# A change to a kernel

A Trainium2 kernel in Tile for eight cores. Each change is traced through the code before it is run; then its result is given, and at the end why.

## The inputs

From the reference program:

~~~python
kernel_name = 'mk_cond_resid_d4_seqx_r4_a94a6c'
~~~

The reference program's inputs, by name, type and shape, before any split over the cores:

~~~text
x: bfloat16 [4, 512, 256]
cond_8: bfloat16 [4, 8]
L0_cond_skill_gate: bfloat16 [8, 256, 1024]
L0_cond_skill_up: bfloat16 [8, 256, 1024]
L0_cond_skill_down: bfloat16 [8, 1024, 256]
L0_cond_shared_gate: bfloat16 [256, 1024]
L0_cond_shared_up: bfloat16 [256, 1024]
L0_cond_shared_down: bfloat16 [1024, 256]
L1_cond_W_up: bfloat16 [8, 512, 256]
L1_cond_b_up: bfloat16 [8, 512]
L1_cond_W_gate: bfloat16 [8, 512, 256]
L1_cond_b_gate: bfloat16 [8, 512]
L1_cond_W_down: bfloat16 [8, 256, 512]
L1_cond_b_down: bfloat16 [8, 256]
L2_cond_weight: bfloat16 [8, 256, 256]
L2_cond_mask: bfloat16 [256, 256]
L2_cond_bias: bfloat16 [256]
L3_cond_W_base: bfloat16 [256, 256]
L3_cond_b_base: bfloat16 [256]
L3_cond_As: bfloat16 [8, 16, 256]
L3_cond_Bs: bfloat16 [8, 256, 16]
~~~

## The kernel

This version passes the check below.

~~~python
import concourse.bass as bass
import concourse.tile as tile
from concourse import mybir
from concourse.libnrt import PhysicalAddress, get_dma_mask_from_physical, logical_to_physical_core_id
from concourse.masks import make_identity
BF16 = mybir.dt.bfloat16
F32 = mybir.dt.float32
U32 = mybir.dt.uint32
ACT = mybir.ActivationFunctionType
ALU = mybir.AluOpType
ENG = mybir.EngineType
P = 128
def input_shard_spec():
    return {
        "x": (("core_a", "core_b"), "hbm", None),
        "cond_8": (("core_a", "core_b"), None),
    }
def kernel(tc, ins, outs):
    nc = tc.nc
    out = outs[0]
    x = ins["x"]
    cond = ins["cond_8"]
    out_rows = out[:, :, :].rearrange("b (h t p) d -> t p (b h) d", h=2, t=2, p=P)
    with (
        tc.tile_pool(name="const", bufs=1) as cp,
        tc.tile_pool(name="wts", bufs=1) as wp,
        tc.tile_pool(name="work", bufs=4) as kp,
        tc.tile_pool(name="psgu", bufs=4, space=bass.MemoryType.PSUM) as pgu,
        tc.tile_pool(name="psacc", bufs=1, space=bass.MemoryType.PSUM) as pacc,
        tc.tile_pool(name="psmisc", bufs=3, space=bass.MemoryType.PSUM) as pm,
    ):
        every = [cp.tile([P, 8, 256], BF16, name=f"every{t}") for t in range(2)]
        mine = [cp.tile([P, 256], BF16, name=f"mine{t}") for t in range(2)]
        ident = cp.tile([P, P], BF16, name="ident")
        warm = cp.tile([P, P], BF16, name="warm")
        nc.vector.memset(warm[:], 0.0)
        make_identity(nc, ident[:])
        pick = cp.tile([P, 8], F32, name="pick")
        nc.gpsimd.memset(pick[:], 1.0)
        nc.gpsimd.affine_select(out=pick[:], in_=pick[:], compare_op=ALU.is_ge, fill=0.0, base=0, pattern=[[-16, 8]], channel_multiplier=1)
        nc.gpsimd.affine_select(out=pick[:], in_=pick[:], compare_op=ALU.is_ge, fill=0.0, base=15, pattern=[[16, 8]], channel_multiplier=-1)
        with tc.manual_schedule(engines={ENG.PE, ENG.DVE, ENG.Activation, ENG.SP}):
            xs = cp.tile([P, 2, 256], BF16, name="xs")
            nc.sync.dma_start(out=xs[:], in_=x[0, :, :].rearrange("(t p) d -> p t d", p=P))
            cbc = cp.tile([P, 8], BF16, name="cbc")
            def view(src, e):
                if e is None:
                    return src[:, :].rearrange("(k p) i -> p k i", p=P)
                return src[bass.ds(e, 1), :, :].rearrange("e (k p) i -> p (e k) i", p=P)
            def load(dst, a):
                nc.sync.dma_start(out=dst, in_=a)
            W = []
            for m in range(3):
                W.append((wp.tile([P, 2, 1024], BF16, name=f"wg{m}"), wp.tile([P, 2, 1024], BF16, name=f"wu{m}"), wp.tile([P, 8, 256], BF16, name=f"wd{m}")))
            def load_mlp(m, e, srcs, lo, hi):
                g, u, d = W[m]
                sg, su, sd = srcs
                load(g[:, :, lo * P:hi * P], view(sg, e)[:, :, lo * P:hi * P])
                load(u[:, :, lo * P:hi * P], view(su, e)[:, :, lo * P:hi * P])
                load(d[:, lo:hi], view(sd, e)[:, lo:hi])
            def load_gu(m, e, srcs, lo, hi):
                for j in range(2):
                    load(W[m][j][:, :, lo * P:hi * P], view(srcs[j], e)[:, :, lo * P:hi * P])
            shared = (ins["L0_cond_shared_gate"], ins["L0_cond_shared_up"], ins["L0_cond_shared_down"])
            skill = (ins["L0_cond_skill_gate"], ins["L0_cond_skill_up"], ins["L0_cond_skill_down"])
            load_gu(0, None, shared, 0, 2)
            load(cbc[:], cond[0:1, :].to_broadcast([P, 8]))
            load(W[0][2][:, 0:2], view(shared[2], None)[:, 0:2])
            for lo, hi in ((2, 5), (5, 8)):
                load_mlp(0, None, shared, lo, hi)
            dum = cp.tile([P, 2], F32, name="dum")
            nc.scalar.activation(out=dum[:], in_=warm[:, 0:2], func=ACT.Gelu_apprx_tanh)
            pw0 = pgu.tile([P, 2, 2, P], F32, name="gu")
            def warm_up(n):
                for _ in range(n):
                    nc.tensor.matmul(pw0[:, 0, 0], lhsT=warm[:], rhs=warm[:], start=True, stop=True)
            warm_up(18)
            xT = cp.tile([P, 2, 256], BF16, name="xT")
            for k in range(2):
                pt = pm.tile([P, 256], BF16, name="pm")
                for t in range(2):
                    nc.tensor.transpose(pt[:, t * P:(t + 1) * P], xs[:, t, k * P:(k + 1) * P], ident[:])
                if k == 0:
                    nc.vector.tensor_copy(out=xT[:, k], in_=pt[:])
                else:
                    nc.scalar.activation(out=xT[:, k], in_=pt[:], func=ACT.Copy)
            warm_up(3)
            cf = cp.tile([P, 8], F32, name="cf")
            nc.vector.tensor_copy(out=cf[:], in_=cbc[:])
            top = cp.tile([P, 8], F32, name="top")
            idx = cp.tile([P, 8], U32, name="idx")
            nc.vector.max(out=top[:], in_=cf[:])
            nc.vector.max_index(out=idx[:], in_max=top[:], in_values=cf[:])
            wx = cp.tile([P, 2], F32, name="wx")
            dl = cp.tile([P, 2], F32, name="dl")
            nc.vector.tensor_tensor(out=dl[:, 0:1], in0=top[:, 0:1], in1=top[:, 1:2], op=ALU.subtract)
            nc.scalar.activation(out=dl[:, 1:2], in_=dl[:, 0:1], func=ACT.Tanh, scale=0.5)
            nc.vector.tensor_scalar(out=wx[:, 0:1], in0=dl[:, 1:2], scalar1=0.5, scalar2=0.5, op0=ALU.mult, op1=ALU.add)
            nc.vector.tensor_scalar(out=wx[:, 1:2], in0=dl[:, 1:2], scalar1=-0.5, scalar2=0.5, op0=ALU.mult, op1=ALU.add)
            e1 = nc.sync.value_load(idx[0:1, 0:1], min_val=0, max_val=7)
            e2 = nc.sync.value_load(idx[0:1, 1:2], min_val=0, max_val=7)
            w2 = wp.tile([P, 8, 2, 256], BF16, name="w2")
            def load_w2(q):
                load(w2[:, 2 * q:2 * q + 2], ins["L2_cond_weight"][2 * q:2 * q + 2, :, :].rearrange("g (k p) t -> p g k t", p=P))
            load_gu(1, e1, skill, 0, 4)
            load(W[1][2][:], view(skill[2], e1))
            load_gu(1, e1, skill, 4, 8)
            load_w2(0)
            load_w2(1)
            load_gu(2, e2, skill, 0, 4)
            Bs = wp.tile([P, 2, 8, 16], BF16, name="Bs")
            for k in range(2):
                load(Bs[:, k], ins["L3_cond_Bs"][:, k * P:(k + 1) * P, :].rearrange("e p r -> p e r"))
            load(W[2][2][:, 0:4], view(skill[2], e2)[:, 0:4])
            wb = wp.tile([P, 2, 256], BF16, name="wb")
            load(wb[:], view(ins["L3_cond_W_base"], None))
            for k in range(2):
                nc.gpsimd.tensor_tensor(out=wb[:, k, k * P:(k + 1) * P], in0=wb[:, k, k * P:(k + 1) * P], in1=ident[:], op=ALU.add)
            As = wp.tile([P, 256], BF16, name="As")
            load(As[:], ins["L3_cond_As"][:, :, :].rearrange("e r c -> (e r) c"))
            load_w2(2)
            load_gu(2, e2, skill, 4, 6)
            load_w2(3)
            load_gu(2, e2, skill, 6, 8)
            for i in (4, 6):
                load(W[2][2][:, i:i + 2], view(skill[2], e2)[:, i:i + 2])
            wup = wp.tile([P, 4, 256], BF16, name="wup")
            load(wup[:], view(ins["L1_cond_W_up"], e1))
            mk = wp.tile([P, 2, 256], BF16, name="mk")
            load(mk[:], view(ins["L2_cond_mask"], None))
            brow = wp.tile([12, P], BF16, name="brow")
            load(brow[0:4, :], ins["L1_cond_b_up"][bass.ds(e1, 1), :].rearrange("e (k p) -> (e k) p", p=P))
            load(brow[4:8, :], ins["L1_cond_b_gate"][bass.ds(e1, 1), :].rearrange("e (k p) -> (e k) p", p=P))
            load(brow[8:10, :], ins["L1_cond_b_down"][bass.ds(e1, 1), :].rearrange("e (k p) -> (e k) p", p=P))
            load(brow[10:12, :], ins["L2_cond_bias"][:].rearrange("(k p) -> k p", p=P))
            wgt = wp.tile([P, 4, 256], BF16, name="wgt")
            load(wgt[:], view(ins["L1_cond_W_gate"], e1))
            wdn = wp.tile([P, 2, 512], BF16, name="wdn")
            load(wdn[:], view(ins["L1_cond_W_down"], e1))
            b3 = wp.tile([P, 256], BF16, name="b3")
            load(b3[:], ins["L3_cond_b_base"][:].rearrange("(o d) -> o d", o=1).to_broadcast([P, 256]))
            pid = nc.sync.partition_id()
            for t in range(2):
                nc.gpsimd.memset(every[t][:], 0.0)
            acc = pacc.tile([P, 2, 256], F32, name="acc")
            wsc = [None, wx[:, 0:1], wx[:, 1:2]]
            tiles = [(m, i) for m in range(3) for i in range(8)]
            def gate_up(m, i):
                ps = pgu.tile([P, 2, 256], F32, name="gu")
                for j in range(2):
                    for k in range(2):
                        nc.tensor.matmul(ps[:, j], lhsT=W[m][j][:, k, i * P:(i + 1) * P], rhs=xT[:, k], start=(k == 0), stop=(k == 1))
                ge = kp.tile([P, 256], F32, name="ge")
                nc.scalar.activation(out=ge[:], in_=ps[:, 0], func=ACT.Gelu_apprx_tanh)
                hd = kp.tile([P, 256], BF16, name="hd")
                if m == 0:
                    nc.vector.tensor_tensor(out=hd[:], in0=ge[:], in1=ps[:, 1], op=ALU.mult)
                else:
                    nc.vector.scalar_tensor_tensor(out=hd[:], in0=ge[:], scalar=wsc[m], in1=ps[:, 1], op0=ALU.mult, op1=ALU.mult)
                return m, i, hd
            def down(m, i, hd):
                for k in range(2):
                    nc.tensor.matmul(acc[:, k], lhsT=W[m][2][:, i, k * P:(k + 1) * P], rhs=hd[:],
                                     start=(m, i, k) == (0, 0, 0), stop=(m, i, k) == (2, 7, 1), skip_group_check=True)
            wacc = cp.tile([P, 2, 256], F32, name="wacc")
            wacp = cp.tile([P, 2, 256], F32, name="wacp")
            w2b = cp.tile([P, 2, 256], BF16, name="w2b")
            def w_dve(g):
                if g == 0:
                    nc.vector.tensor_scalar(out=wacc[:], in0=w2[:, g], scalar1=cf[:, g:g + 1], scalar2=None, op0=ALU.mult)
                else:
                    nc.vector.scalar_tensor_tensor(out=wacc[:], in0=w2[:, g], scalar=cf[:, g:g + 1], in1=wacc[:], op0=ALU.mult, op1=ALU.add)
            def w_pool(g):
                if g == 3:
                    nc.scalar.activation(out=wacp[:], in_=w2[:, g], func=ACT.Copy, scale=cf[:, g:g + 1])
                else:
                    wy = kp.tile([P, 2, 256], F32, name="wy", bufs=2)
                    nc.scalar.activation(out=wy[:], in_=w2[:, g], func=ACT.Copy, scale=cf[:, g:g + 1])
                    nc.gpsimd.tensor_tensor(out=wacp[:], in0=wacp[:], in1=wy[:], op=ALU.add)
            def w_merge():
                nc.gpsimd.tensor_tensor(out=wacc[:], in0=wacc[:], in1=wacp[:], op=ALU.add)
            def w_mask():
                nc.gpsimd.tensor_tensor(out=w2b[:], in0=wacc[:], in1=mk[:], op=ALU.mult)
            BsT = cp.tile([P, 256], BF16, name="BsT")
            P3 = cp.tile([P, 2, 256], BF16, name="P3")
            c2 = cp.tile([P, 1], F32, name="c2")
            cpick = cp.tile([P, 8], F32, name="cpick")
            def p3_scale():
                nc.vector.scalar_tensor_tensor(out=cpick[:], in0=cf[:], scalar=2.0, in1=pick[:], op0=ALU.mult, op1=ALU.mult, accum_out=c2[:])
            def p3_lora():
                pbs = pm.tile([P, 256], BF16, name="pm")
                for k in range(2):
                    nc.tensor.transpose(pbs[:, k * P:(k + 1) * P], Bs[:, k].rearrange("p e r -> p (e r)"), ident[:])
                nc.vector.tensor_scalar(out=BsT[:], in0=pbs[:], scalar1=c2[:], scalar2=None, op0=ALU.mult)
            def p3_half(c):
                pp = pm.tile([P, 256], F32, name="pm")
                for o in range(2):
                    nc.tensor.matmul(pp[:, o * P:(o + 1) * P], lhsT=wb[:, o, c * P:(c + 1) * P], rhs=ident[:], start=(o == 0), stop=False, skip_group_check=True)
                nc.tensor.matmul(pp[:], lhsT=As[:, c * P:(c + 1) * P], rhs=BsT[:], start=False, stop=True, skip_group_check=True)
                if c == 0:
                    nc.vector.tensor_copy(out=P3[:, c], in_=pp[:])
                else:
                    nc.scalar.activation(out=P3[:, c], in_=pp[:], func=ACT.Copy)
            A = cp.tile([P, 2, 256], BF16, name="A")
            def a_half(t):
                pa = pm.tile([P, 256], F32, name="pm")
                for o in range(2):
                    nc.tensor.matmul(pa[:], lhsT=w2b[:, o, t * P:(t + 1) * P], rhs=P3[:, o], start=(o == 0), stop=(o == 1))
                nc.vector.tensor_tensor(out=A[:, t], in0=pa[:], in1=P3[:, t], op=ALU.add)
            WA = cp.tile([P, 4, 256], BF16, name="WA")
            def wa_quarter(h):
                pw = pm.tile([P, 256], F32, name="pm")
                for k in range(2):
                    nc.tensor.matmul(pw[:], lhsT=wdn[:, k, h * P:(h + 1) * P], rhs=A[:, k], start=(k == 0), stop=(k == 1))
                nc.scalar.activation(out=WA[:, h], in_=pw[:], func=ACT.Copy)
            uT = cp.tile([P, 2, 512], BF16, name="uT")
            gT = cp.tile([P, 2, 512], BF16, name="gT")
            def flip(dst, src, k, pool=pm, name="pm"):
                pt = pool.tile([P, 512], BF16, name=name)
                for h in range(4):
                    nc.tensor.transpose(pt[:, h * P:(h + 1) * P], src[:, h, k * P:(k + 1) * P], ident[:])
                def evac(eng):
                    if eng is nc.vector:
                        eng.tensor_copy(out=dst[:, k], in_=pt[:])
                    else:
                        eng.activation(out=dst[:, k], in_=pt[:], func=ACT.Copy)
                return evac
            bcol = cp.tile([P, 12], F32, name="bcol")
            bb16 = cp.tile([P, 2], BF16, name="bb16")
            bias = cp.tile([P, 256], F32, name="bias")
            def bias_cols():
                pb = pm.tile([P, 256], BF16, name="pm")
                nc.tensor.transpose(pb[:, 0:12], brow[:], ident[0:12, 0:12])
                nc.vector.tensor_copy(out=bcol[:], in_=pb[:, 0:12])
                nc.vector.tensor_copy(out=bb16[:], in_=bcol[:, 10:12])
            def bias_row():
                pbi = pgu.tile([P, 256], F32, name="gu")
                for o in range(2):
                    nc.tensor.matmul(pbi[:], lhsT=bb16[:, o:o + 1].to_broadcast([P, P]), rhs=P3[:, o], start=(o == 0), stop=(o == 1))
                return pbi
            def bias_out(pbi):
                nc.vector.tensor_tensor(out=bias[:], in0=pbi[:], in1=b3[:], op=ALU.add)
            side = {
                (1, 4): [lambda: w_dve(0)], (1, 6): [lambda: w_dve(1)], (1, 7): [lambda: w_pool(3)],
                (2, 0): [lambda: w_dve(2), p3_scale], (2, 1): [p3_lora], (2, 2): [lambda: w_dve(4), lambda: w_pool(5)], (2, 3): [lambda: p3_half(0)],
                (2, 4): [lambda: w_pool(7)], (2, 5): [lambda: w_dve(6), w_merge, lambda: p3_half(1)],
            }
            pend = []
            for tile_ in tiles:
                pend.append(gate_up(*tile_))
                for f in side.get(tile_, []):
                    f()
                if len(pend) > 2:
                    down(*pend.pop(0))
            flip(uT, wup, 0)(nc.vector)
            flip(uT, wup, 1)(nc.scalar)
            nc.scalar.activation(out=dum[:], in_=warm[:, 0:2], func=ACT.Silu)
            down(*pend.pop(0))
            down(*pend.pop(0))
            x1 = cp.tile([P, 2, 2, P], BF16, name="x1")
            x1b = cp.tile([P, 2, 2, P], BF16, name="x1b")
            def x1_of(t):
                nc.vector.tensor_tensor(out=x1[:, t], in0=acc[:, :, t * P:(t + 1) * P], in1=xT[:, :, t * P:(t + 1) * P], op=ALU.add)
            def x1b_of(t):
                for k in range(2):
                    nc.gpsimd.tensor_tensor(out=x1b[:, t, k], in0=x1[:, t, k], in1=bcol[:, 8 + k:9 + k].to_broadcast([P, P]), op=ALU.add)
            x1_of(0)
            bias_cols()
            gt = [flip(gT, wgt, k, pgu, "gu") for k in range(2)]
            gt[0](nc.vector)
            x1_of(1)
            gt[1](nc.vector)
            w_mask()
            x1b_of(0)
            x1b_of(1)
            def proj(ww, t, hs, n):
                ps = pgu.tile([P, n, P], F32, name="gu")
                for a, h in enumerate(hs):
                    for k in range(2):
                        nc.tensor.matmul(ps[:, a], lhsT=ww[:, k, h * P:(h + 1) * P], rhs=x1[:, t, k], start=(k == 0), stop=(k == 1))
                return [(t, h, ps[:, a]) for a, h in enumerate(hs)]
            si = {}
            hid = {}
            def silu(todo):
                for t, h, ps in todo:
                    si[t, h] = kp.tile([P, P], F32, name="si")
                    nc.scalar.activation(out=si[t, h][:], in_=ps, func=ACT.Silu, bias=bcol[:, h:h + 1])
            def gated(todo):
                for t, h, ps in todo:
                    hid[t, h] = kp.tile([P, P], BF16, name="hh", bufs=8)
                    nc.vector.scalar_tensor_tensor(out=hid[t, h][:], in0=ps, scalar=bcol[:, 4 + h:5 + h], in1=si[t, h][:], op0=ALU.add, op1=ALU.mult)
            def final(t, cols):
                po = [pm.tile([P, 256], F32, name="pm") for _ in cols]
                for p, c in zip(po, cols):
                    for k in range(2):
                        nc.tensor.matmul(p[:, c], lhsT=x1b[:, t, k], rhs=A[:, k, c], start=(k == 0), stop=False)
                for p, c in zip(po, cols):
                    for h in range(4):
                        nc.tensor.matmul(p[:, c], lhsT=hid[t, h][:], rhs=WA[:, h, c], start=False, stop=(h == 3))
                    nc.vector.tensor_tensor(out=mine[t][:, c], in0=p[:, c], in1=bias[:, c], op=ALU.add)
            halves = [[slice(0, 256)], [slice(0, P), slice(P, 256)]]
            silu(proj(uT, 0, range(4), 4))
            a_half(0)
            a_half(1)
            todo = proj(gT, 0, range(4), 4)
            bias_out(bias_row())
            gated(todo)
            for h in range(4):
                wa_quarter(h)
            silu(proj(uT, 1, (0, 1), 2))
            gated(proj(gT, 1, (0,), 1))
            final(0, halves[0])
            silu(proj(uT, 1, (2, 3), 2))
            gated(proj(gT, 1, (1,), 1))
            gated(proj(gT, 1, (2, 3), 2))
            final(1, halves[1])
        groups = [(t, lo, hi) for t in range(2) for lo, hi in ((1, 4), (4, 8))]
        with tc.collective(replica_groups=[list(range(8))], shared_outs=[every[0][:], every[1][:]], sems=4) as cc:
            for arm in tc.SwitchCoreId([ENG.Pool], n=256):
                r = arm.logical % 8
                chip = [logical_to_physical_core_id(arm.logical - r + s, arm.node_id_4) for s in range(8)]
                root = PhysicalAddress.from_phys(chip[0], node_id=arm.node_id_4)
                masks = [get_dma_mask_from_physical(c, chip[0]) for c in chip]
                if r == 0:
                    cc.wait_entry_barrier(synchronizes=[every[0][:], every[1][:]])
                for n, (t, lo, hi) in enumerate(groups):
                    if lo <= r < hi:
                        for c in halves[t]:
                            cc.remote_dma(every[t][:, r, c], mine[t][:, c], remote_sem=cc.sems[n], pid=root.pnc, routing_id=root.rid, dma_engine_mask=masks[r])
                    elif r == 0:
                        cc.wait_inc(cc.sems[n], len(halves[t]) * sum(m.bit_count() for m in masks[lo:hi]), acquire=[every[t][:, lo:hi]])
        with tc.manual_schedule(engines={ENG.SP, ENG.Activation}):
            nc.scalar.dma_start(out=out_rows[0][:, 0], in_=mine[0][:])
            for n, (t, lo, hi) in enumerate(groups):
                if n == 2:
                    nc.sync.dma_start(out=out_rows[1][:, 0], in_=mine[1][:])
                nc.sync.dma_start(out=out_rows[t][:, lo:hi], in_=every[t][:, lo:hi], cond=pid == 0)
~~~

## The check

Each version is built for the chip and then run in the instruction-level simulator with its race detector on. The run must end, and the outputs must be finite and agree with the reference within bounds. A version can fail by a data race, a semaphore race, a deadlock, NaN or inf, wrong values, a read of memory that it has not written, or a refusal by the build. The simulator fills memory that was never written with NaN and refuses most reads of bytes that still belong to an earlier tile. Tile gives a tile its slot at its first write; tiles of one tag take their slots in the order in which the code first writes them, while other ready work may be reordered; a deadlock over slots is found when the kernel is built.

## Change 1, to the kernel above

~~~diff
--- before.py
+++ after.py
@@ -107,10 +107,14 @@
             load_gu(1, e1, skill, 4, 8)
             load_w2(0)
             load_w2(1)
+            brow = wp.tile([12, P], BF16, name="brow")
+            load(brow[0:4, :], ins["L1_cond_b_up"][bass.ds(e1, 1), :].rearrange("e (k p) -> (e k) p", p=P))
+            load(brow[4:8, :], ins["L1_cond_b_gate"][bass.ds(e1, 1), :].rearrange("e (k p) -> (e k) p", p=P))
             load_gu(2, e2, skill, 0, 4)
-            Bs = wp.tile([P, 2, 8, 16], BF16, name="Bs")
-            for k in range(2):
-                load(Bs[:, k], ins["L3_cond_Bs"][:, k * P:(k + 1) * P, :].rearrange("e p r -> p e r"))
+            load(brow[8:10, :], ins["L1_cond_b_down"][bass.ds(e1, 1), :].rearrange("e (k p) -> (e k) p", p=P))
+            load(brow[10:12, :], ins["L2_cond_bias"][:].rearrange("(k p) -> k p", p=P))
+            Bs = wp.tile([P, 8, 2, 16], BF16, name="Bs")
+            load(Bs[:].rearrange("p e j r -> p e (j r)"), ins["L3_cond_Bs"][:, :, :].rearrange("e (p j) r -> p e (j r)", j=2))
             load(W[2][2][:, 0:4], view(skill[2], e2)[:, 0:4])
             wb = wp.tile([P, 2, 256], BF16, name="wb")
             load(wb[:], view(ins["L3_cond_W_base"], None))
@@ -128,13 +132,9 @@
             load(wup[:], view(ins["L1_cond_W_up"], e1))
             mk = wp.tile([P, 2, 256], BF16, name="mk")
             load(mk[:], view(ins["L2_cond_mask"], None))
-            brow = wp.tile([12, P], BF16, name="brow")
-            load(brow[0:4, :], ins["L1_cond_b_up"][bass.ds(e1, 1), :].rearrange("e (k p) -> (e k) p", p=P))
-            load(brow[4:8, :], ins["L1_cond_b_gate"][bass.ds(e1, 1), :].rearrange("e (k p) -> (e k) p", p=P))
-            load(brow[8:10, :], ins["L1_cond_b_down"][bass.ds(e1, 1), :].rearrange("e (k p) -> (e k) p", p=P))
-            load(brow[10:12, :], ins["L2_cond_bias"][:].rearrange("(k p) -> k p", p=P))
             wgt = wp.tile([P, 4, 256], BF16, name="wgt")
-            load(wgt[:], view(ins["L1_cond_W_gate"], e1))
+            for h in range(2):
+                load(wgt[:, 2 * h:2 * h + 2], view(ins["L1_cond_W_gate"], e1)[:, 2 * h:2 * h + 2])
             wdn = wp.tile([P, 2, 512], BF16, name="wdn")
             load(wdn[:], view(ins["L1_cond_W_down"], e1))
             b3 = wp.tile([P, 256], BF16, name="b3")
@@ -189,9 +189,9 @@
                 nc.vector.scalar_tensor_tensor(out=cpick[:], in0=cf[:], scalar=2.0, in1=pick[:], op0=ALU.mult, op1=ALU.mult, accum_out=c2[:])
             def p3_lora():
                 pbs = pm.tile([P, 256], BF16, name="pm")
-                for k in range(2):
-                    nc.tensor.transpose(pbs[:, k * P:(k + 1) * P], Bs[:, k].rearrange("p e r -> p (e r)"), ident[:])
-                nc.vector.tensor_scalar(out=BsT[:], in0=pbs[:], scalar1=c2[:], scalar2=None, op0=ALU.mult)
+                for j in range(2):
+                    nc.tensor.transpose(pbs[:, j * P:(j + 1) * P], Bs[:, :, j], ident[:])
+                nc.vector.tensor_scalar(out=BsT[:], in0=pbs[:].rearrange("q (j p) -> q p j", j=2), scalar1=c2[:], scalar2=None, op0=ALU.mult)
             def p3_half(c):
                 pp = pm.tile([P, 256], F32, name="pm")
                 for o in range(2):
~~~

### Trace

1. The diff, hunk by hunk.
 - The `brow` tile and its first two loads move ahead of `load_gu(2, e2, skill, 0, 4)`, and its last two move directly after that call.
 - `Bs` goes from `[P, 2, 8, 16]` with two DMAs to `[P, 8, 2, 16]` with one DMA. The row split changes from `(k p)` to `(p j)`.
 - The old `brow` block is removed.
 - The `wgt` load splits into two DMAs of two k-blocks each.
 - `p3_lora` transposes `Bs[:, :, j]`, then reads `pbs` through `"q (j p) -> q p j"` into `BsT`.
 - Tag names, PSUM pools and semaphores stay as they were.

2. Does the moved `brow` use something not yet defined? It uses `e1`, and `e1 = nc.sync.value_load(idx[0:1, 0:1], ...)` stands before `load_gu(1, e1, ...)`, which precedes the new place. `wp` is already open. `load` and `bass` exist. The four loads write rows 0:4, 4:8, 8:10 and 10:12, which is all 12 rows. The only reader is `nc.tensor.transpose(pb[:, 0:12], brow[:], ident[0:12, 0:12])` in `bias_cols`, much later in the code. No row is left out, and the read is a tracked dependency on all four DMAs.

3. Does moving `brow` alter slot order or create a wait? `wp` has `bufs=1`, and `brow` is the only tile of its name, so no release is awaited. The SP queue takes these loads in code order. Their destinations have no earlier reader, so SP does not stop on PE, DVE or Activation because of them. No cycle can start here.

4. `Bs` space: 2*8*16*2 = 512 bytes per partition before, and 8*2*16*2 = 512 after. The sum does not change.

5. The new `Bs` DMA, by shape. The source `L3_cond_Bs` is indexed as [8, 256, 16] by the old slices (`k * P:(k + 1) * P` for k = 0, 1). `"e (p j) r -> p e (j r)"` with j=2 gives [128, 8, 32]. Strides: p steps 2*16 = 32 elements, e steps 4096. j steps 16 and r steps 1, so (j r) merges into a run of 32. Destination: `Bs[:].rearrange("p e j r -> p e (j r)")` is [128, 8, 32], with j stepping 16 and r stepping 1, also mergeable. Shapes agree, and the partition is dim 0 alone, as the Trainium skill's SBUF rule on operands demands. Each run is 64 bytes: slow, but legal. Elements written per partition: 8*32 = 256, the entire tile. No byte of `Bs` stays unwritten.

6. Contents after the load: `Bs[p, e, j, r]` = source[e, 2p + j, r]. First trip p = 0: rows 0 and 1. Middle p = 64: rows 128 and 129. Last p = 127: rows 254 and 255. Every row of 256 appears once.

7. The transposes. `Bs[:, :, j]` is [128, 8, 16] with e stepping 32 and r stepping 1, so 128 values per partition in (e, r) order. It cannot be merged to one dim, since 16 != 32, which explains why the old `rearrange("p e r -> p (e r)")` is gone. Is a two-level free pattern legal for a TensorE operand? The Trainium skill's SBUF description gives an operand a start address and step/count pairs of a 4-D layout, with later dims as element steps along the partition, so the engine can walk it. 128 columns fit the array. Start of j = 1 is 16 elements, or 32 bytes, which is element aligned. Whether the builder compares tensor rank rather than free size is not printed; the hardware rules refuse nothing.

8. What the transposes write: `pbs[:, j * P:(j + 1) * P]`, j = 0 on columns 0..127 and j = 1 on 128..255, BF16 output of BF16 input. Each output run is 128 elements at unit step, even in length and 4-byte aligned, so the skill's pairwise write of 2-byte transposes places each element at its own address. The second transpose clears bits only, not data; nothing accumulates there. `pbs[q, j*128 + p]` with q = e*16 + r holds source[e, 2p + j, r].

9. The evacuation. `pbs[:].rearrange("q (j p) -> q p j", j=2)` is [128, 128, 2], p step 1, j step 128. Written in order into `BsT[:]`, element p*2 + j receives `pbs[q, j*128 + p]`, which is source[e, 2p + j, r]. Column 0: p=0, j=0, row 0. Column 1: j=1, row 1 from pbs column 128. Column 129: p=64, j=1, row 129. Column 255: p=127, j=1, row 255. So `BsT[q, c]` is row c, exactly the former layout, and `As` with `"e r c -> (e r) c"` has the same q. `p3_half` needs no edit.

10. Legality of that read: VectorE reads one PSUM tensor of bf16 at element alignment, allowed for any dtype; a stride of 256 bytes costs speed only. The pattern stays inside 512 bytes of one bank. The output in SBUF is 2-D [128, 256] while in0 is [128, 128, 2]. Does the mismatch of dims matter? Free counts are both 256 and the stream order is defined on each side. Nothing printed shows the builder demanding equal dims, and the hardware takes separate patterns for each operand. This remains the point not closed by a printed line.

11. `c2[:]` is a [P, 1] F32 scalar written by `p3_scale` at (2, 0); `p3_lora` runs at (2, 1). That order is untouched. `pm` allocation order is untouched as well: one `pbs`, same tag, same release.

12. `wgt` halves: `view(..., e1)` is [128, 4, 256]; slices 0:2 and 2:4 cover all of dim 1. The slicing of a dynamic view on dim 1 has the same form as `view(skill[2], e2)[:, 0:4]`. `flip` reads `src[:, h, ...]` for h = 0..3, depending on both DMAs. Complete.

13. DMA count: `Bs` loses one and `wgt` gains one. Each has its own tracked completion, with no hand-written wait to adjust.

14. Weighing. The permutation closes end to end, all bytes are written before reading, and no wait or slot changes. The riskiest new access is the interleaved read of `pbs` into flat `BsT`, with the rank-3 transpose operand beside it; element counts of 256 and 128 close the values, and a refusal by the builder over rank is the remaining danger. The forecast is a pass.

Verdict before the run: it passes the check (chance of passing: 77 in 100).

### Result

The version was refused by the build.

~~~text
AssertionError: matmul: the stationary operand (lhsT) lowers to [[256, 128], [32, 8], [1, 16]], which must be a [K, M] pattern with exactly one free dimension (got 3 dims including the partition dim); slice or rearrange lhsT so its free dims merge (the compiler back end: "RHS AP can only have one free dimension")
~~~

## Trying a fix

Step 7 found this access but took the general 4-D operand rule for permission. The message's `[32, 8], [1, 16]` is `Bs[:, :, j]`, the data operand that `nc.tensor.transpose` passes as lhsT: 8 blocks of 16 at step 32, unmergeable, where one free dimension is required.

~~~diff
--- before.py
+++ after.py
@@ -116,4 +116,7 @@
             Bs = wp.tile([P, 8, 2, 16], BF16, name="Bs")
             load(Bs[:].rearrange("p e j r -> p e (j r)"), ins["L3_cond_Bs"][:, :, :].rearrange("e (p j) r -> p e (j r)", j=2))
+            Bj = wp.tile([P, 2, 8, 16], BF16, name="Bj")
+            for j in range(2):
+                nc.gpsimd.tensor_copy(out=Bj[:, j], in_=Bs[:, :, j])
             load(W[2][2][:, 0:4], view(skill[2], e2)[:, 0:4])
             wb = wp.tile([P, 2, 256], BF16, name="wb")
@@ -191,6 +194,6 @@
                 pbs = pm.tile([P, 256], BF16, name="pm")
                 for j in range(2):
-                    nc.tensor.transpose(pbs[:, j * P:(j + 1) * P], Bs[:, :, j], ident[:])
-                nc.vector.tensor_scalar(out=BsT[:], in0=pbs[:].rearrange("q (j p) -> q p j", j=2), scalar1=c2[:], scalar2=None, op0=ALU.mult)
+                    nc.tensor.transpose(pbs[:, j * P:(j + 1) * P], Bj[:, j].rearrange("p e r -> p (e r)"), ident[:])
+                nc.vector.tensor_scalar(out=BsT[:].rearrange("q (p j) -> q p j", j=2), in0=pbs[:].rearrange("q (j p) -> q p j", j=2), scalar1=c2[:], scalar2=None, op0=ALU.mult)
             def p3_half(c):
                 pp = pm.tile([P, 256], F32, name="pm")
~~~

`Bj[:, j]` holds 8 blocks of 16 back to back, so they merge into one run of 128 and the single 64-byte-run DMA stays. Both copies have equal shapes and cover all 256 elements. `Bj` adds 512 bytes per partition and two Pool instructions with tracked waits. Giving `BsT` the same [128, 128, 2] shape as its input removes the rank mismatch of step 10. The remaining risk is another builder rule on the interleaved read; a pass is likely. Chance of passing: 90 in 100.

The patched version passed the check.

The run confirms that the build accepts `Bj` as the transposes' source and that the outputs agree with the reference; the patched version was not run on a chip. The patch cures the fault and keeps the single `Bs` DMA. It gives up 512 bytes per partition and adds two Pool copies before the transposes. The reshaped `BsT` output was not tested alone, so it is not shown to be needed.

## Why change 1 failed

The deciding rule comes from the message: the stationary operand takes exactly one free dimension. A PE transpose is a matmul with the data as one operand, so it falls under that rule. Before the change, `Bs[:, k]` of `[P, 2, 8, 16]` had `e` at step 16, and `rearrange("p e r -> p (e r)")` merged it to 128 elements at step 1.

On a chip. The build refuses this version, so no program exists and nothing reaches a chip.

The trace in hindsight. Step 7 went wrong. It derived the shape that was refused, noted "It cannot be merged to one dim", and even tied this to the removed `rearrange`. It then passed the operand on the general 4-D operand layout of the SBUF rules and concluded "the hardware rules refuse nothing", assuming that a stationary operand may use every dim of that layout.

The printed code gave a warning: the old line flattened `p e r -> p (e r)` before transposing, and other stationary operands, such as `wb[:, o, c * P:(c + 1) * P]`, have one free dimension. The Trainium skill's account of weight loading speaks of a column count and, for fast weight load, of one step between columns.

Step 10 left open whether a flat `BsT` may be written from the three-dim view of `pbs`. The patched version gives both sides the same dims, so its run does not settle that question. Step 14 ranked the lhsT operand only "beside it". The layout arithmetic in steps 5, 6, 8 and 9 recounts correctly.

To carry over. When a change re-lays a tile that feeds `nc.tensor.transpose` or an lhsT, write out the sliced operand's step and count pairs and check that its free dims merge into one. A general operand layout does not settle what the stationary operand accepts.
